# A change to a kernel

A Trainium2 kernel in raw Bass. Each change is traced through the code before it is run; then its result is given, and at the end why.

## The kernel

This version passes the check below. Parts that the changes do not touch are left out, as marked.

~~~python
from contextlib import ExitStack
import numpy as np
import concourse.bass as bass
from concourse import mybir
F32, BF16, I32, U32 = mybir.dt.float32, mybir.dt.bfloat16, mybir.dt.int32, mybir.dt.uint32
ALU = mybir.AluOpType
ACT = mybir.ActivationFunctionType
AX = mybir.AxisListType
P = 128
N, C, EDGES = 3125, 256, 53125
TILES = -(-N // P)
LAST = N - (TILES - 1) * P
PAIRS = -(-EDGES // (2 * P))
ITEMS = PAIRS + TILES - 1
# ... lines 15 to 17 left out
GB = PAIRS // 2
# ... lines 19 to 21 left out
HID = 1024
EXPERTS = 8
# ... lines 24 to 28 left out
        self.eng, self.sem, self.base, self.local, self.per, self.start, self.turns = eng, sem, 0, 0, None, 0, 0
# ... lines 30 to 47 left out
def apart(ph, eng):
    eng.sem_inc(ph.passes, 1)
def ready(t, slots=2):
    return t + slots + 1
def free(t):
    return t + 1
def sweep(eng, n, step):
    with eng.Fori(0, n // 2) as i:
# ... lines 56 to 59 left out
def staggered(eng, n, steps, order=None):
# ... lines 61 to 69 left out
    with eng.Fori(0, (n - depth) // 2) as i:
# ... lines 71 to 74 left out
        turn(done, r, n - done)
def ringed(eng, n, ring, steps):
    assert n % ring == 0
    depth = len(steps) - 1
    steps = [s if s else (lambda t, r, i: None) for s in steps]
    def turn(base, i, r, limit):
        for j, step in enumerate(steps):
            d = r + depth - j
            if d >= 0 and d < limit:
                step(base + d, d % ring, i + d // ring)
    for r in range(-depth, 0):
        turn(0, 0, r, n)
    with eng.Fori(0, n // ring - 1) as i:
        for r in range(ring):
            turn(i * ring, i, r, n)
    for r in range(ring):
        turn(n - ring, n // ring - 1, r, ring)
class Kit:
# ... lines 93 to 99 stand in the diff
        self.iota_row = sb("iota_row", [P, 256], F32)
        self.iota_p = sb("iota_p", [P, 1], F32)
        self.x = sb("x", [P, TILES, C], F32)
        self.h = sb("h", [P, TILES, TABW], F32)
        self.acc = sb("acc", [P, TILES, ACCW], F32)
        self.item_tile = sb("item_tile", [1, ITEMS + 8], I32)
        self.src_of = sb("src_of", [P, SUBP], I32)
        self.dst_in = sb("dst_in", [P, SUBP], F32)
        self.src_hi = sb("src_hi", [P, SUBP], F32)
        self.is_last = sb("is_last", [P, SUBP], F32)
        self.dst_rows = dram("dst_rows", [SUBP, P], BF16)
        self.src_rows = dram("src_rows", [SUBP, P], BF16)
        self.key_rows = dram("key_rows", [SUBP + 1, P], F32)
        self.off_rows = dram("off_rows", [SUBP, P], F32)
        self.kv_table = dram("kv_table", [TILES * P, 512], F32)
        self.h_table = dram("h_table", [TILES * P, TABW], F32)
        self.h_table3 = dram("h_table3", [TILES * P, 257], F32)
        self.routed_in = dram("routed_in", [SLOTS_X * P, C], F32)
        self.routed_out = dram("routed_out", [SLOTS_X * P, C], F32)
    def sb(self, name, shape, dt):
        return self.ctx.enter_context(self.nc.sbuf_tensor(name, shape, dt))
    def dram(self, name, shape, dt):
        return self.nc.dram_tensor(name, shape, dt, kind="Internal").ap()
class Phase:
    def __init__(self, k, name):
        self.k, self.name, self.ctx, self.sems = k, name, ExitStack(), []
# ... lines 126 to 128 left out
    def __exit__(self, *a):
        self.ctx.__exit__(*a)
        self.k.nc.clear_and_free_semaphores(self.sems)
        self.k.nc.all_engine_barrier()
    def sem(self, name):
        self.sems.append(self.k.nc.alloc_semaphore(name=f"{self.name}_{name}"))
        return self.sems[-1]
    def sb(self, name, shape, dt=F32):
        return self.ctx.enter_context(self.k.nc.sbuf_tensor(f"{self.name}_{name}", shape, dt))
    def block(self):
        return self.ctx.enter_context(self.k.nc.Block())
def wide(row):
    return row.rearrange("(a c) -> a c", a=1).to_broadcast([P, row.shape[0]])
def phase_constants(k, rstd, shift):
    nc = k.nc
    with Phase(k, "const") as ph:
        cleared, base, link = ph.sem("cleared"), ph.sem("base"), ph.sem("link")
# ... lines 146 to 149 left out
        def _(pool):
            nc.gpsimd.memset(k.x[:, TILES - 1, :], 0.0).then_inc(cleared, 1)
            nc.gpsimd.iota(k.iota_row[:], pattern=[[1, 256]], base=0, channel_multiplier=0,
# ... lines 153 to 156 left out
        def _(dve):
# ... lines 158 to 161 left out
            v.tensor_scalar(k.ident[:], k.iota_row[:, 0:P], k.iota_p[:, 0:1], None, ALU.is_equal)
            v.tensor_scalar(k.before[:], k.iota_row[:, 0:P], k.iota_p[:, 0:1], None, ALU.is_gt)
# ... lines 164 to 171 left out
        def _(sp):
# ... lines 173 to 176 left out
            sp.wait_ge(cleared, 1)
            sp.dma_start(k.x[0:LAST, TILES - 1, :], k.ins["x"][(TILES - 1) * P:N, :]).then_inc(loaded[-1], 16)
            sp.wait_ge(loaded[-1], 32)
def phase_items(k):
    nc = k.nc
    tail = EDGES - (PAIRS - 1) * 2 * P
    with Phase(k, "items") as ph:
# ... lines 184 to 231 left out
        def _(pe):
            pe.wait_ge(fed, 1)
            for b in range(2):
                mm = nc.tensor.matmul(k.ps[0][0:TILES - 1, 0:1], passed[0:GB, b, :], k.ones[0:GB, 0:1],
                                      start=(b == 0), stop=(b == 1))
            mm.then_inc(made, 1)
            pe.wait_ge(fed, 2)
            nc.tensor.matmul(k.ps[1][:, 0:ITEMS], k.ones[0:TILES - 1, :], stepped[0:TILES - 1, :], start=True, stop=True)
            for b, (k0, m) in enumerate(kb):
                mm = nc.tensor.matmul(k.ps[2 + b][0:m, 0:1], stepped[0:TILES - 1, k0:k0 + m], k.ones[0:TILES - 1, 0:1],
                                      start=True, stop=True)
            mm.then_inc(made, 1)
            pe.wait_ge(fed, 3)
            for a, arr in enumerate((dst, src)):
                for s in range(2):
                    for b in range(2):
                        mm = nc.tensor.matmul(k.ps[4 + 2 * a + s][:, 0:ITEMS], arr[0:GB, b, s * P:(s + 1) * P],
                                              sel[0:GB, b, :], start=(b == 0), stop=(b == 1))
            mm.then_inc(made, 1)
            pe.wait_ge(fed, 4)
            for a, arr in enumerate((dst, src)):
                for q, (k0, m) in enumerate(kb):
                    for b in range(2):
                        mm = nc.tensor.matmul(k.ps[[0, 1][a]][0:m, q * 256:q * 256 + 256], sel[0:GB, b, k0:k0 + m],
                                              arr[0:GB, b, :], start=(b == 0), stop=(b == 1))
            mm.then_inc(made, 1)
        @block.vector
        def _(dve):
# ... lines 260 to 269 left out
            for b in range(2):
                last = v.tensor_scalar(passed[:, b, :], lim[:], dst[:, b, 255:256], None, ALU.is_gt)
# ... lines 272 to 356 left out
def phase_dense(k, name, kb, outs, stage, per_stage, evac, per_evac, loads=(), sb=(), stores=(), exps=None, evac_act=None, ahead=None):
    nc = k.nc
    with Phase(k, name) as ph:
        ph.buf = {n: ph.sb(n, shape, dt) for n, shape, dt in sb}
# ... lines 361 to 366 left out
        ph.capped, ph.exped, ph.summed, ph.divided = (ph.sem(s) for s in ("capped", "exped", "summed", "divided"))
# ... lines 368 to 372 left out
        def _(sp):
            for dst, src in loads:
                sp.dma_start(ph.buf[dst][:] if isinstance(dst, str) else dst, src).then_inc(loaded, 16)
            for last, dst, src in stores:
                sp.wait_ge(taken, ready(last))
                if evac_act:
                    sp.wait_ge(act_taken, ready(last))
# ... lines 380 to 385 left out
        def _(dve):
# ... lines 387 to 392 left out
            def stage_step(t, slot):
                dve.wait_ge(turned, free(t))
# ... lines 395 to 397 left out
            def evac_step(t, slot):
                dve.wait_ge(made, ready(t))
# ... lines 400 to 409 left out
        def _(act):
            act.sem_inc(copied, 2)
            def copy_step(t, slot):
                act.wait_ge(turned, ready(t))
                act.wait_ge(made, free(t))
                nc.scalar.copy(turned_tile[:, slot, :], pst[slot][:, 0:kb * P]).then_inc(copied, 1)
            def exp_step(t, slot):
                act.wait_ge(ph.capped, t + 1)
                act.activation(ph.buf[exps][:, slot, :], ph.buf[exps][:, slot, :], ACT.Exp).then_inc(ph.exped, 1)
            def evac_step(t, slot):
                act.wait_ge(made, ready(t))
# ... lines 421 to 425 left out
        def _(pe):
# ... lines 427 to 430 left out
            def turn_step(t, slot):
                pe.wait_ge(staged, ready(t))
                pe.wait_ge(copied, free(t))
                for b in range(kb):
                    mm = nc.tensor.transpose(pst[slot][:, b * P:(b + 1) * P], staged_tile[:, slot, b * P:(b + 1) * P],
                                             k.ident[:])
                mm.then_inc(turned, 1)
            def product_step(t, slot):
                pe.wait_ge(copied, ready(t))
                pe.wait_ge(taken, free(t))
                if evac_act:
                    pe.wait_ge(act_taken, free(t))
                for j, (w, width) in enumerate(outs):
                    wt = ph.buf[w] if isinstance(w, str) else w
                    for b in range(kb):
                        mm = nc.tensor.matmul(pso[slot][j][:, 0:width], turned_tile[:, slot, b * P:(b + 1) * P],
                                              wt[:, b, 0:width], start=(b == 0), stop=(b == kb - 1))
                mm.then_inc(made, 1)
# ... lines 449 to 456 left out
def row(buf, t, a, b):
    return buf[:, bass.ds(t, 1), a:b].rearrange("p a c -> p (a c)")
# ... lines 459 to 471 left out
        sb=[("wq", [P, 2, C], F32), ("wkv", [P, 2, 2 * C], F32), ("bq", [P, C], F32), ("bkv", [P, 2 * C], F32)],
# ... lines 473 to 475 left out
def load_batches(sp, used, credits, tables, row_in, between=lambda: None):
    def load(b, slot):
        for table, tile in tables:
            sp.dma_start(tile[:, slot, :], item_rows(table, 4 * b, 4)).then_inc(row_in[slot], 16)
# ... lines 480 to 483 left out
        for slot in range(2):
            sp.wait_ge(used, i * 8 + (4 * slot + 4 + credits))
            load(2 * i + (2 + slot), slot)
def phase_attention_edges(k):
    nc = k.nc
    RING = 8
    S = 4
    W = C + HEADS0
    with Phase(k, "edges0") as ph:
        rows = ph.sb("rows", [P, RING, 2, 2 * C])
        index = ph.sb("index", [P, RING, 2], I32)
# ... lines 495 to 497 left out
        hot = ph.sb("hot", [P, S, 2 * P])
# ... lines 499 to 504 left out
        cleared, consts, indexed = ph.sem("cleared"), ph.sem("consts"), ph.sem("indexed")
        gathered = [ph.sem(f"gathered{r}") for r in range(RING)]
        row_in = [ph.sem(f"row_in{s}") for s in range(2)]
        hot_t_made, q_made, multiplied, reduced, clipped, exped, hot_made, weighted, summed, added = (
# ... lines 509 to 523 left out
        def _(pool):
            def gather(t, r, i):
                pool.wait_ge(indexed, t + 1)
                apart(ph, pool)
                for s in range(2):
                    nc.gpsimd.indirect_dma_start(rows[:, r, s, :], None, k.kv_table,
                                                 bass.IndirectOffsetOnAxis(ap=index[:, r, s:s + 1], axis=0)
                                                 ).then_inc(gathered[r], 16)
                if isinstance(t, int) and t == 1:
                    nc.gpsimd.memset(k.acc[:, :, 0:W], 0.0).then_inc(cleared, 1)
# ... lines 534 to 539 left out
        def _(act):
# ... lines 541 to 543 left out
            def one_hot_t(t, r, i):
                act.wait_ge(row_in[r // 4], (i + 1) * 16)
                act.wait_ge(q_made, free(t))
# ... lines 547 to 551 left out
            def exps(t, r, i):
                act.wait_ge(clipped, ready(t, S))
                act.wait_ge(summed, free(t))
                act.activation(out_rows[:, r % S, :, C:W], score[:, r % S, :].rearrange("p (s h) -> p s h", s=2),
                               ACT.Exp).then_inc(exped, 1)
            def one_hot(t, r, i):
                for s in range(2):
                    last = act.activation(hot[:, r % S, s * P:(s + 1) * P], k.iota_row[:, 0:P], ACT.Abs,
                                          bias=k.dst_in[:, bass.ds(2 * t + s, 1)], scale=-1.0)
                last.then_inc(link_h, 1)
# ... lines 562 to 571 left out
        def _(pe):
            pe.sem_inc(q_made, S)
            pe.sem_inc(summed, S)
            def q_of_edges(t, r, i):
                n = pe.value_load(k.item_tile[0:1, bass.ds(t, 1)], min_val=0, max_val=TILES - 1)
                pe.wait_ge(hot_t_made, ready(t, S))
                pe.wait_ge(multiplied, free(t))
                for s in range(2):
                    mm = nc.tensor.matmul(psq[r % S][:, s * C:(s + 1) * C], hot_t[:, r % S, s * P:(s + 1) * P],
                                          row(k.h, n, 0, C), start=True, stop=True)
                mm.then_inc(q_made, 1)
            def sums(t, r, i):
                pe.wait_ge(weighted, ready(t, S))
                pe.wait_ge(exped, ready(t, S))
                pe.wait_ge(hot_made, ready(t, S))
                pe.wait_ge(added, free(t))
                for s in range(2):
                    mm = nc.tensor.matmul(pso[r % S][:, 0:W], hot[:, r % S, s * P:(s + 1) * P], out_rows[:, r % S, s, :],
                                          start=(s == 0), stop=(s == 1))
                mm.then_inc(summed, 1)
            ringed(pe, ITEMS, RING, [q_of_edges, None, None, None, None, sums])
        @block.vector
        def _(dve):
# ... lines 595 to 597 left out
            v.tensor_scalar(minus_p[:], k.iota_p[:], -1.0, None, ALU.mult).then_inc(consts, 1)
            for s in (multiplied, reduced, clipped, weighted, added):
                dve.sem_inc(s, S)
            def stage_index(t, r):
                v.tensor_copy(index[:, r, :], k.src_of[:, bass.ds(2 * t, 2)]).then_inc(indexed, 1)
            def multiply(t, r, i):
                dve.wait_ge(gathered[r], (i + 1) * 32)
                dve.wait_ge(q_made, ready(t, S))
                dve.wait_ge(reduced, t + S - 1)
                v.tensor_tensor(prod[:, r % 2, :], psq[r % S][:, 0:2 * C], rows[:, r, :, 0:C], ALU.mult).then_inc(multiplied, 1)
            def reduce(t, r, i):
                dve.wait_ge(multiplied, ready(t, S))
                dve.wait_ge(exped, free(t))
                v.tensor_reduce(score[:, r % S, :], prod[:, r % 2, :].rearrange("p (g d) -> p g d", d=HD0), AX.X, ALU.add
                                ).then_inc(reduced, 1)
            def clip(t, r, i):
                dve.wait_ge(reduced, ready(t, S))
                v.tensor_scalar(score[:, r % S, :], score[:, r % S, :], 10.0, -10.0, ALU.min, ALU.max).then_inc(clipped, 1)
            def weigh(t, r, i):
                dve.wait_ge(summed, free(t))
                dve.wait_ge(exped, ready(t, S))
                e = out_rows[:, r % S, :, C:W].rearrange("p s (h o) -> p s h o", o=1).to_broadcast([P, 2, HEADS0, HD0])
                v.tensor_tensor(out_rows[:, r % S, :, 0:C].rearrange("p s (h d) -> p s h d", d=HD0),
                                rows[:, r, :, C:2 * C].rearrange("p s (h d) -> p s h d", d=HD0), e, ALU.mult
                                ).then_inc(weighted, 1)
            def add(t, r, i):
                n = dve.value_load(k.item_tile[0:1, bass.ds(t, 1)], min_val=0, max_val=TILES - 1)
                dve.wait_ge(weighted, ready(t, S))
                stage_index(t + RING, r)
                dve.wait_ge(summed, ready(t, S))
                dve.wait_ge(cleared, 1)
                dve.wait_ge(added, t + S)
                v.tensor_tensor(row(k.acc, n, 0, W), row(k.acc, n, 0, W), pso[r % S][:, 0:W], ALU.add
                                ).then_inc(added, 1)
# ... lines 632 to 659 left out
        self.rows, self.turned = ph.sb("rows", [P, 2, C]), ph.sb("turned", [P, 2, 2, P])
# ... lines 661 to 666 left out
def ffn_tensor(k, f, pe, n, wait_rows, wait_up, wait_down, multi):
# ... lines 668 to 672 left out
    def turn(t, slot):
        wait_rows(pe, t, slot)
        pe.wait_ge(f.copies, free(t))
        for b in range(2):
            mm = nc.tensor.transpose(pst[slot][:, b * P:(b + 1) * P], f.rows[:, slot, b:C:2], k.ident[:])
        mm.then_inc(f.turns, 1)
    def up(t, slot):
        wait_up(pe, t, slot)
        pe.wait_ge(f.copies, ready(t))
        pe.wait_ge(f.gelus, free(t))
        w = slot if multi else 0
        for j in range(HID // P):
            for b in range(2):
                mm = nc.tensor.matmul(psh[slot][j // 4][:, (j % 4) * P:(j % 4 + 1) * P], f.w1[:, w, b, j:HID:HID // P],
                                      f.turned[:, slot, b, :], start=(b == 0), stop=(b == 1))
        mm.then_inc(f.ups, 1)
    def down(t, slot):
        wait_down(pe, t, slot)
        pe.wait_ge(f.gelus, ready(t))
        pe.wait_ge(f.taken, free(t))
        w = slot if multi else 0
        for j in range(HID // P):
            mm = nc.tensor.matmul(pso[slot][:, 0:C], f.hidden[:, slot, j, :], f.w2[:, w, j, :],
                                  start=(j == 0), stop=(j == HID // P - 1))
        mm.then_inc(f.downs, 1)
    staggered(pe, n, [turn, up, down])
def turned_copy(k, f, dve, wait_up, multi, affine):
    v = k.nc.vector
    dve.sem_inc(f.copies, 2)
    def copy(t, slot):
        w = slot if multi else 0
        wait_up(dve, t, slot)
        dve.wait_ge(f.turns, ready(t))
        dve.wait_ge(f.ups, free(t))
        ps = k.ps[slot]
        if affine:
            for b in range(2):
                last = v.tensor_scalar(f.turned[:, slot, b, :], ps[:, b * P:(b + 1) * P], f.g[:, w, b:b + 1],
                                       f.b[:, w, b:b + 1], ALU.mult, ALU.add)
        else:
            last = v.tensor_copy(f.turned[:, slot, :, :], ps[:, 0:2 * P].rearrange("p (b n) -> p b n", b=2))
        last.then_inc(f.copies, 1)
    return copy
def ffn_scalar(k, f, act, n, wait_up, multi):
    act.sem_inc(f.gelus, 2)
    def gelu(t, slot):
        w = slot if multi else 0
        wait_up(act, t, slot)
        act.wait_ge(f.ups, ready(t))
        act.wait_ge(f.downs, free(t))
        for j in range(HID // P):
            last = act.activation(f.hidden[:, slot, j, :], k.ps[2 + 2 * slot + j // 4][:, (j % 4) * P:(j % 4 + 1) * P],
                                  ACT.Gelu, bias=f.b1[:, w, j:j + 1])
        last.then_inc(f.gelus, 1)
    act.activation(f.warm[:], k.ones[:, 0:1], ACT.Gelu)
    sweep(act, n, gelu)
def phase_node_ffn(k, rstd, shift):
    nc, a = k.nc, k.ins
    with Phase(k, "ffn0") as ph:
# ... lines 732 to 746 left out
        def _(pe):
            pe.wait_ge(f.weights_in, 16 * len(loads))
            ffn_tensor(k, f, pe, TILES, lambda e, t, s: e.wait_ge(f.rows_ready, ready(t)),
# ... lines 750 to 755 left out
        def _(dve):
# ... lines 757 to 761 left out
            def stage(t, slot):
                dve.wait_ge(f.turns, free(t))
                v.tensor_scalar(f.rows[:, slot, :], row(k.h, t, 0, C), rstd[:, bass.ds(t, 1)], shift[:, bass.ds(t, 1)],
                                ALU.mult, ALU.add).then_inc(f.rows_ready, 1)
            def take(t, slot):
                c.at(t)
                c(v.tensor_tensor(part[:, slot, :], row(k.h, t, 0, C), f.b2[:, 0, :], ALU.add))
                dve.wait_ge(f.downs, ready(t))
                c(v.tensor_tensor(part[:, slot, :], part[:, slot, :], k.ps[6 + slot][:, 0:C], ALU.add))
                v.tensor_tensor(row(k.x, t, 0, C), row(k.x, t, 0, C), part[:, slot, :], ALU.add).then_inc(f.taken, 1)
            staggered(dve, TILES, [stage, turned_copy(k, f, dve, lambda e, t, s: None, False, True), None, take])
class Route:
    def __init__(self, k, ctx, name):
        def sb(n, shape, dt):
            return ctx.enter_context(k.nc.sbuf_tensor(f"{name}_{n}", shape, dt))
# ... lines 777 to 780 left out
def phase_gate(k, name, r, wg, bg, rstd, shift):
    nc = k.nc
    def stage(ph, t, slot, dst, c):
        for d in (row(k.h, t, 0, C), dst):
            last = nc.vector.tensor_scalar(d, row(k.x, t, 0, C), rstd[:, bass.ds(t, 1)], shift[:, bass.ds(t, 1)],
# ... lines 786 to 792 left out
def phase_route(k, name, r):
    nc = k.nc
    TE = TILES * EXPERTS
    with Phase(k, name) as ph:
        hot = ph.sb("hot", [P, 2, TILES, EXPERTS])
# ... lines 798 to 882 left out
def phase_experts(k, name, r, prefix, norm):
# ... lines 884 to 887 left out
    with Phase(k, name) as ph:
# ... lines 889 to 900 left out
        def _(sp):
            def expert(t):
                return sp.value_load(r.expert[0:1, bass.ds(t, 1)], min_val=0, max_val=EXPERTS - 1)
            def load_rows(t, slot):
                sp.wait_ge(f.turns, free(t))
                sp.dma_start(f.rows[:, slot, :], k.routed_in[bass.ds(t * P, P), :]).then_inc(f.rows_in[slot], 16)
            def load_up(t, slot):
                n, s = expert(t), f.up_in[slot]
                sp.wait_ge(f.gelus, free(t))
                sp.dma_start(f.w1[:, slot], w["W1"][bass.ds(n, 1)].rearrange("a (p b) n -> p (a b) n", b=2)).then_inc(s, 16)
                sp.dma_start(f.b1[:, slot, :], w["b1"][bass.ds(n, 1)].rearrange("a (p j) -> p (a j)", p=P)).then_inc(s, 16)
                if norm:
                    for tile, n_ in ((f.g, "ln_g"), (f.b, "ln_b")):
                        sp.dma_start(tile[:, slot, :], w[n_][bass.ds(n, 1)].rearrange("a (p b) -> p (a b)", b=2)).then_inc(s, 16)
            def load_down(t, slot):
                n, s = expert(t), f.down_in[slot]
                sp.wait_ge(f.taken, free(t))
                sp.dma_start(f.w2[:, slot], w["W2"][bass.ds(n, 1)].rearrange("a (p j) n -> p (a j) n", p=P)).then_inc(s, 16)
                sp.dma_start(f.b2[:, slot, :], w["b2"][bass.ds(n, 1)].to_broadcast([P, C])).then_inc(s, 16)
# ... lines 920 to 927 left out
        def _(dve):
            dve.sem_inc(f.taken, 2)
            def take(t, slot):
                down_there(dve, t, slot)
                dve.wait_ge(f.downs, ready(t))
                dve.wait_ge(drained, free(t))
# ... lines 934 to 936 left out
        def _(pool):
            pool.sem_inc(drained, 2)
            def store(t, slot):
                pool.wait_ge(f.taken, ready(t))
                pool.dma_start(k.routed_out[bass.ds(t * P, P), :], result[:, slot, :]).then_inc(stored, 16)
# ... lines 942 to 944 left out
def phase_combine(k, name, r, rstd, shift, last):
    nc = k.nc
    RING = 8
    with Phase(k, name) as ph:
        got = ph.sb("got", [P, RING, C])
        gathered = [ph.sem(f"gathered{i}") for i in range(RING)]
        added, link, stored = ph.sem("added"), ph.sem("link"), ph.sem("stored")
# ... lines 952 to 955 left out
        def _(pool):
            for i, (t, j) in enumerate(steps):
                m_ = P if t < TILES - 1 else LAST
                if i >= RING:
                    pool.wait_ge(added, i - RING + 1)
                nc.gpsimd.indirect_dma_start(got[0:m_, i % RING, :], None, k.routed_out,
                                             bass.IndirectOffsetOnAxis(ap=r.place[0:m_, t, j:j + 1], axis=0)
                                             ).then_inc(gathered[i % RING], 16)
        @block.vector
        def _(dve):
            v, c = nc.vector, Chain(dve, link)
            for i, (t, j) in enumerate(steps):
                m_ = P if t < TILES - 1 else LAST
                dve.wait_ge(gathered[i % RING], 16 * (i // RING + 1))
                if i:
                    dve.wait_ge(added, i)
                v.scalar_tensor_tensor(k.x[0:m_, t, :], got[0:m_, i % RING, :], r.share[0:m_, t, j:j + 1], k.x[0:m_, t, :],
                                       ALU.mult, ALU.add).then_inc(added, 1)
                if m and t % 5 == 4 and j == 1:
                    dve.wait_ge(added, i + 1)
# ... lines 976 to 983 left out
        def _(sp):
            if last:
                for g in range(TILES // 5):
                    n = 5 if g < TILES // 5 - 1 else 4
                    sp.wait_ge(added, 2 * (5 * g + n))
                    sp.dma_start(k.out[5 * g * P:(5 * g + n) * P, :].rearrange("(t p) c -> p t c", p=P),
                                 k.x[:, 5 * g:5 * g + n, :]).then_inc(stored, 16)
                sp.wait_ge(added, 2 * TILES)
# ... lines 992 to 1000 left out
class Spans:
    def __init__(self, k, ctx):
        def sb(n, shape):
            return ctx.enter_context(k.nc.sbuf_tensor(f"span_{n}", shape, BF16))
# ... lines 1005 to 1012 left out
def phase_spans(k, s, layers):
# ... lines 1014 to 1023 left out
    with Phase(k, "spans") as ph:
# ... lines 1025 to 1048 left out
        def _(dve):
            v, c = nc.vector, Chain(dve, link)
            dve.wait_ge(loaded, 16 * (2 + BLK + 8))
            def penalty(dst, flag):
                c(v.tensor_scalar(dst, flag, 1.0, BIG, ALU.subtract, ALU.mult))
            c(v.memset(same[:, :, 0:1], 0.0))
            c(v.tensor_tensor(same[:, :, 1:P], key[:, :, 1:P], key[:, :, 0:P - 1], ALU.is_equal))
            penalty(s.prev[:], same[:])
            c(v.tensor_tensor(same[:, :, 0:P - 1], key[:, :, 1:P], key[:, :, 0:P - 1], ALU.is_equal))
            c(v.memset(same[:, :, P - 1:P], 0.0))
            penalty(s.next[:], same[:])
            c(v.tensor_tensor(same[:, :, P - 1], key[:, :, P - 1], first_next[:], ALU.is_equal))
            c(v.tensor_scalar(same[:], same[:], -1.0, 1.0, ALU.mult, ALU.add))
            c(v.tensor_scalar(low[:], off[:], 0.0, None, ALU.is_ge))
            c(v.tensor_scalar(off[:], off[:], float(P), None, ALU.is_lt))
            c(v.tensor_tensor(low[:], low[:], off[:], ALU.mult))
            penalty(s.in_item[:], low[:])
            c(v.tensor_tensor(same[:], same[:], low[:], ALU.mult))
            dve.sem_inc(flagged, 1)
            for b in range(BLK):
                c(v.tensor_scalar(off[:, b, :], key[:, b, :], key[:, b, 0:1], None, ALU.is_equal))
                c(v.tensor_scalar(low[:, b, :], key[:, b, :], key[:, b, P - 1:P], None, ALU.is_equal))
            penalty(s.head[:], off[:])
            penalty(s.tail[:], low[:])
            c(v.tensor_tensor(s.carry[:, 1:SUBP + 1], first[:, 1:SUBP + 1], last_[:, 0:SUBP], ALU.is_equal))
# ... lines 1074 to 1076 left out
            c(v.tensor_tensor(first[:], first[:], last_[:], ALU.is_equal))
# ... lines 1078 to 1082 left out
            dve.wait_ge(w_loaded, 48 * len(parts))
            for w, (vec, _), wa, wt, av in parts:
                heads, width = vec.shape
                for b in range(wt.shape[1]):
                    for i in range(2):
                        p = prod[:, 0, 0:heads * width]
                        c(v.tensor_tensor(p, wt[:, b, :], av[:, i, :], ALU.mult))
                        c(v.tensor_reduce(wa[:, b, i * heads:(i + 1) * heads], p.rearrange("p (h d) -> p h d", d=width), AX.X, ALU.add))
        @block.tensor
        def _(pe):
            pe.wait_ge(flagged, 1)
            for b in range(BLK):
                mm = nc.tensor.transpose(k.ps[0][:, b * P:(b + 1) * P], same[:, b, :], k.ident[:])
            mm.then_inc(turned, 1)
class Gat:
    def __init__(self, buf, n, heads, width, table):
        self.n, self.H, self.D, self.table = n, heads, width, table
        self.W = heads * (width + 1)
# ... lines 1101 to 1108 stand in the diff
    @staticmethod
    def buffers(k, ctx, heads):
        shapes = {"of_node": [P, 2 * heads, TILES], "of_src": [P, heads, SUBP], "shared": [P, max(2 * heads * SUBP, 8 * ACCW)],
                  "last_max": [P, SUBS, heads + 1], "own": [P, heads, TILES], "inv": [P, heads, TILES]}
        return {n: ctx.enter_context(k.nc.sbuf_tensor(f"gat_{n}", s, F32)) for n, s in shapes.items()}
def phase_gat_dense(k, g, kb, w, wa, ahead, stage, sb, loads):
    nc = k.nc
    H, D = g.H, g.D
    def node(t):
        return k.h[:, bass.ds(t, 1), 0:g.W].rearrange("p a (h d) -> p (a h) d", d=D + 1)
    def evac(ph, t, slot, ps, c):
        v = nc.vector
        apart(ph, c.eng)
        v.tensor_copy(node(t)[:, :, D], k.ones[:, 0:H])
        return v.tensor_copy(g.of_node[:, :, bass.ds(t, 1)].rearrange("p h a -> p (h a)"), ps[1][:, 0:2 * H])
    def evac_act(t, ps):
        return nc.scalar.copy(node(t)[:, :, 0:D], ps[0][:, 0:H * D].rearrange("p (h d) -> p h d", d=D))
    phase_dense(k, f"gat{g.n}", kb, [("w", H * D), (wa, 2 * H)], stage, 0, evac, 0,
                sb=sb + [("w", [P, kb, H * D], F32)], loads=loads + [("w", weights(w))],
                exps="neg" if ahead else None, evac_act=evac_act, ahead=ahead,
                stores=tile_stores(g.table, k.h, g.W))
def phase_gat_scores(k, g):
    nc, H = k.nc, g.H
    RING = 8
    HT = H * TILES
    with Phase(k, f"gat{g.n}_scores") as ph:
        rows = ph.sb("rows", [P, 2, 2, 4 * 256], BF16)
        hot = ph.sb("hot", [P, 4, 2, 256], BF16)
# ... lines 1137 to 1147 left out
        def _(sp):
            load_batches(sp, hots, 4, [(k.src_rows, rows[:, 0]), (k.dst_rows, rows[:, 1])], row_in)
        @block.gpsimd
        def _(pool):
            pool.sem_inc(chosen, 4)
            pool.wait_ge(cut, 1)
            def choose(t, r, i):
                n = pool.value_load(k.item_tile[0:1, bass.ds(t, 1)], min_val=0, max_val=TILES - 1)
                pool.wait_ge(made, free(t))
                apart(ph, pool)
                nc.gpsimd.tensor_copy(of_item[:, r % 4, :, :],
                                      parts[:].rearrange("p c (h t) -> p c h t", t=TILES)[:, :, :, bass.ds(n, 1)]
                                      .rearrange("p c h a -> p c (h a)")).then_inc(chosen, 1)
            ringed(pool, ITEMS, RING, [choose])
        @block.tensor
        def _(pe):
            pe.sem_inc(made, 4)
            pe.wait_ge(cut, 1)
            def products(t, r, i):
                slot = r % 4
                pe.wait_ge(hots, ready(t, 4))
                pe.wait_ge(chosen, ready(t, 4))
                pe.wait_ge(masked, free(t))
                pe.wait_ge(dst_taken, free(t))
                for s in range(2):
                    for p in range(3):
                        nc.tensor.matmul(bank[slot][:, s * HT:(s + 1) * HT], hot[:, slot, 0, s * P:(s + 1) * P],
                                         parts[:, p, 0:HT], start=(p == 0), stop=(p == 2))
                for s in range(2):
                    for p in range(3):
                        mm = nc.tensor.matmul(dst_bank[slot][:, s * 2 * H:(s + 1) * 2 * H],
                                              hot[:, slot, 1, s * P:(s + 1) * P],
                                              of_item[:, slot, p, :], start=(p == 0), stop=(p == 2))
                mm.then_inc(made, 1)
            ringed(pe, ITEMS, RING, [products])
        @block.scalar
        def _(act):
            act.sem_inc(dst_taken, 4)
            def take(t, r, i):
                act.wait_ge(made, ready(t, 4))
                act.copy(g.of_dst[:, :, bass.ds(2 * t, 2)],
                         dst_bank[r % 4][:, 0:4 * H].rearrange("p (s h) -> p h s", s=2)).then_inc(dst_taken, 1)
            ringed(act, ITEMS, RING, [take])
        @block.vector
        def _(dve):
# ... lines 1193 to 1196 left out
            v.memset(g.of_src[:, :, SUBS:SUBP], 0.0)
# ... lines 1198 to 1204 left out
            def one_hots(t, r, i):
                dve.wait_ge(row_in[r // 4], (i + 1) * 32)
                dve.wait_ge(made, free(t))
                if r % 4 == 0:
                    v.tensor_tensor(tile_hot[:, r // 4], k.iota_row[:, 0:TILES].rearrange("p (a n) -> p a n", a=1).to_broadcast([P, 8, TILES]),
                                    k.src_hi[:, bass.ds(2 * t, 8)].rearrange("p (s a) -> p s a", a=1).to_broadcast([P, 8, TILES]),
                                    ALU.is_equal)
                v.tensor_scalar(hot[:, r % 4, :, :], rows[:, :, r // 4, r % 4 * 256:(r % 4 + 1) * 256], k.iota_p[:, 0:1], None,
                                ALU.is_equal).then_inc(hots, 1)
            def mask(t, r, i):
                dve.wait_ge(hots, ready(t, 4))
                dve.wait_ge(made, ready(t, 4))
                dve.wait_ge(picks, free(t))
                v.tensor_tensor(picked[:, r % 2], bank[r % 4][:, 0:2 * HT].rearrange("p (s h n) -> p s h n", s=2, h=H),
                                tile_hot[:, r // 4, r % 4 * 2:r % 4 * 2 + 2].rearrange("p s (a n) -> p s a n", a=1).to_broadcast([P, 2, H, TILES]), ALU.mult
                                ).then_inc(masked, 1)
            def pick(t, r, i):
                dve.wait_ge(masked, ready(t, 4))
                v.tensor_reduce(g.of_src[:, :, bass.ds(2 * t, 2)].rearrange("p h s -> p s h"), picked[:, r % 2], AX.X, ALU.add
                                ).then_inc(picks, 1)
            ringed(dve, ITEMS, RING, [one_hots, None, mask, pick])
def phase_gat_softmax(k, g, s):
    nc, H = k.nc, g.H
    with Phase(k, f"gat{g.n}_softmax") as ph:
# ... lines 1229 to 1237 left out
        def _(pe):
            for h in range(H):
                for b in range(BLK):
                    mm = nc.tensor.transpose(k.ps[h][:, b * P:(b + 1) * P], g.of_src[:, h, b * P:(b + 1) * P], k.ident[:])
                mm.then_inc(turned, 1)
            for way, (data, col) in enumerate(((run, P - 1), (back, 0))):
                pe.wait_ge(scanned, way + 1)
                for b in range(BLK):
                    mm = nc.tensor.transpose(k.ps[4][0:H, b * P:(b + 1) * P], data[:, :, b, col], k.ident[:])
                mm.then_inc(ends_in, 1)
                pe.wait_ge(carried, way + 1)
                for b in range(BLK):
                    mm = nc.tensor.transpose(k.ps[5][:, b * H:(b + 1) * H], into[0:H, b * P:(b + 1) * P], k.ident[0:H, 0:H])
                mm.then_inc(cins, 1)
            pe.wait_ge(passed, 1)
            for h in range(H):
                for b in range(BLK):
                    mm = nc.tensor.transpose(k.ps[h][:, b * P:(b + 1) * P], back[:, h, b, :], k.ident[:])
                mm.then_inc(back_out, 1)
        @block.gpsimd
        def _(pool):
            nc.gpsimd.memset(k.acc[:, :, 0:g.W + H + 1], 0.0)
        @block.scalar
        def _(act):
            act.wait_ge(shifted, 1)
            act.activation(g.of_src[:], z, ACT.Exp).then_inc(exped, 1)
        @block.vector
        def _(dve):
            v, c = nc.vector, Chain(dve, link)
            def flat(a):
                return a.rearrange("p b e -> p (b e)")
            for h in range(H):
                dve.wait_ge(turned, h + 1)
                c(v.tensor_tensor(flat(back[:, h]), k.ps[h][:, 0:SUBP], flat(s.in_item[:]), ALU.add))
                c.mark(v.tensor_tensor_scan(flat(run[:, h]), flat(s.prev[:]), flat(back[:, h]), -BIG, ALU.add, ALU.max))
            c.wait()
            dve.sem_inc(scanned, 1)
            dve.wait_ge(ends_in, 1)
            c(v.tensor_tensor_scan(ends[0:H, :], s.down[0:H, :], k.ps[4][0:H, 0:SUBP], -BIG, ALU.add, ALU.max))
            c.mark(v.memset(into[0:H, 0:1], -BIG))
            c(v.tensor_tensor(into[0:H, 1:SUBP], ends[0:H, 0:SUBP - 1], s.carry[0:H, 1:SUBP], ALU.add))
            dve.sem_inc(carried, 1)
            dve.wait_ge(cins, 1)
# ... lines 1281 to 1297 left out
            c(v.tensor_copy(cin[:], k.ps[5][:, 0:BLK * H].rearrange("p (b h) -> p b h", h=H)))
            for h in range(H):
                for b in range(BLK):
                    c.mark(v.scalar_tensor_tensor(back[:, h, b, :], s.tail[:, b, :], cin[:, b, h:h + 1], back[:, h, b, :],
                                                  ALU.add, ALU.max))
            c.wait()
            dve.sem_inc(passed, 1)
            top, al_s, al_d = run[:].rearrange("p h b e -> p h (b e)"), g.of_dst[:, 0:H, :], g.of_dst[:, H:2 * H, :]
            for h in range(H):
                dve.wait_ge(back_out, h + 1)
                c(v.tensor_tensor(top[:, h, :], k.ps[h][:, 0:SUBP], al_s[:, h, :], ALU.max))
                c(v.tensor_tensor(g.last_max[:, :, h], top[:, h, 0:SUBS], k.is_last[:, 0:SUBS], ALU.mult))
            c(v.tensor_copy(g.last_max[:, :, H], k.is_last[:, 0:SUBS]))
            c(v.tensor_tensor(top, top, al_d, ALU.add))
            c(v.scalar_tensor_tensor(top, top, 0.2, top, ALU.mult, ALU.max))
            c(v.tensor_tensor(z, g.of_src[:], al_d, ALU.add))
            c(v.scalar_tensor_tensor(z, z, 0.2, z, ALU.mult, ALU.max))
            c(v.tensor_tensor(z, z, top, ALU.subtract))
# ... lines 1316 to 1414 stand in the diff
        alone = ph.sb("alone", [P, 1, TILES])
        top, e = (ph.sb(n, [P, 4, TILES])[:, 0:H, :] for n in ("top", "e"))
        link, shifted, exped = ph.sem("link"), ph.sem("shifted"), ph.sem("exped")
        block = ph.block()
        @block.scalar
        def _(act):
            act.wait_ge(shifted, 1)
            act.activation(g.own[:], e, ACT.Exp).then_inc(exped, 1)
        @block.vector
        def _(dve):
            v, c = nc.vector, Chain(dve, link)
            acc = k.acc[:].rearrange("p t w -> p w t")
            al_s, al_d = g.of_node[:, 0:H, :], g.of_node[:, H:2 * H, :]
            c(v.tensor_scalar(alone[:], acc[:, g.W + H:g.W + H + 1, :], -1.0, 1.0, ALU.mult, ALU.add))
            c(v.tensor_tensor(top, al_s, alone[:].to_broadcast([P, H, TILES]), ALU.mult))
            c(v.tensor_tensor(top, top, acc[:, g.W:g.W + H, :], ALU.add))
            c(v.tensor_tensor(top, top, al_s, ALU.max))
            c(v.tensor_tensor(top, top, al_d, ALU.add))
            c(v.scalar_tensor_tensor(top, top, 0.2, top, ALU.mult, ALU.max))
            c(v.tensor_tensor(e, al_s, al_d, ALU.add))
            c(v.scalar_tensor_tensor(e, e, 0.2, e, ALU.mult, ALU.max))
# ... lines 1436 to 1438 left out
            c(v.tensor_tensor(top, g.own[:], acc[:, D:g.W:D + 1, :], ALU.add))
            c(v.tensor_scalar(top, top, 1e-16, None, ALU.add))
            v.reciprocal(g.inv[:], top)
def stage_attended(k, g):
    nc, H, D = k.nc, g.H, g.D
    def stage(ph, t, slot, dst, c):
        v, part = nc.vector, ph.buf["part"]
        for h in range(H):
            a, b = h * (D + 1), h * (D + 1) + D
            c.mark(v.scalar_tensor_tensor(part[:, slot, h * D:(h + 1) * D], row(k.h, t, a, b), g.own[:, h, bass.ds(t, 1)],
                                          row(k.acc, t, a, b), ALU.mult, ALU.add))
        c.wait()
        for h in range(H):
            last = v.scalar_tensor_tensor(dst[:, h * D:(h + 1) * D], part[:, slot, h * D:(h + 1) * D], g.inv[:, h, bass.ds(t, 1)],
                                          ph.buf["bias"][:, h * D:(h + 1) * D], ALU.mult, ALU.add)
        return last
    return stage
def elu_attended(k, g):
    nc, H, D = k.nc, g.H, g.D
    v = nc.vector
    def add_own(ph, t, slot):
        for h in range(H):
            a, b = h * (D + 1), h * (D + 1) + D
            last = v.scalar_tensor_tensor(ph.buf["part"][:, slot, h * D:(h + 1) * D], row(k.h, t, a, b), g.own[:, h, bass.ds(t, 1)],
                                          row(k.acc, t, a, b), ALU.mult, ALU.add)
        last.then_inc(ph.summed, 1)
    def divide(ph, t, slot):
        part = ph.buf["part"][:, slot, :]
        ph.dve.wait_ge(ph.summed, t + 1)
        for h in range(H):
            cols = slice(h * D, (h + 1) * D)
            last = v.scalar_tensor_tensor(part[:, cols], part[:, cols], g.inv[:, h, bass.ds(t, 1)],
                                          ph.buf["bias"][:, cols], ALU.mult, ALU.add)
        last.then_inc(ph.divided, 1)
        ph.dve.wait_ge(ph.divided, 2 * t + 1)
        v.tensor_scalar(ph.buf["neg"][:, slot, :], part, 0.0, None, ALU.min).then_inc(ph.capped, 1)
        v.tensor_scalar(part, part, 0.0, -1.0, ALU.max, ALU.add).then_inc(ph.divided, 1)
    def stage(ph, t, slot, dst, c):
        c.eng.wait_ge(ph.divided, 2 * t + 2)
        c.eng.wait_ge(ph.exped, t + 1)
        return v.tensor_tensor(dst, ph.buf["part"][:, slot, :], ph.buf["neg"][:, slot, :], ALU.add)
# ... lines 1480 to 1506 left out
def attention_layers(k, rstd, shift):
    a = k.ins
    heads, width = a["L1_gnn_a_src1"].shape
    with ExitStack() as ctx:
        s = Spans(k, ctx)
        buf = Gat.buffers(k, ctx, heads)
# ... lines 1513 to 1518 left out
        ahead, stage, sb, loads, kb = None, stage_normed(k, k.x, rstd, shift), [], [], C // P
        for n, H, D, table in ((1, heads, width, k.h_table), (2, heads, width, k.h_table), (3, 1, C, k.h_table3)):
# ... lines 1521 to 1571 left out
~~~

## The check

Each version is built for the chip and then run in the instruction-level simulator with its race detector on. The run must end, and the outputs must be finite and agree with the reference within bounds. A version can fail by a data race, a semaphore race, a deadlock, NaN or inf, wrong values, a read of memory that it has not written, or a refusal by the build. The simulator fills memory that was never written with NaN and refuses most reads of bytes that still belong to an earlier tile.

## Change 1, to the kernel above

~~~diff
--- before.py
+++ after.py
@@ -93,7 +93,8 @@
     def __init__(self, nc, ctx, ins, out):
         self.nc, self.ctx, self.ins, self.out = nc, ctx, ins, out
         sb, dram = self.sb, self.dram
-        self.ps = [ctx.enter_context(nc.psum_tensor(f"ps{i}", [P, 512], F32)) for i in range(8)]
+        self.psum = ctx.enter_context(nc.psum_tensor("ps", [P, 8, 512], F32))
+        self.ps = [self.psum[:, i, :] for i in range(8)]
         self.ident = sb("ident", [P, P], F32)
         self.ones = sb("ones", [P, P], F32)
         self.before = sb("before", [P, P], F32)
@@ -1101,8 +1102,8 @@
         self.of_node = buf["of_node"][:, 0:2 * heads, :]
         self.of_src = buf["of_src"][:, 0:heads, :]
         self.of_dst = buf["shared"][:, 0:2 * heads * SUBP].rearrange("p (h e) -> p h e", e=SUBP)
-        ring = 8 if heads == 1 else 4
-        self.rows = buf["shared"][:, 0:ring * 2 * self.W].rearrange("p (r s w) -> p r s w", s=2, w=self.W)
+        self.ring = 8 if heads == 1 else 4
+        self.rows = buf["shared"][:, 0:self.ring * 2 * self.W].rearrange("p (r s w) -> p r s w", s=2, w=self.W)
         self.last_max = buf["last_max"][:, :, 0:heads + 1]
         self.own = buf["own"][:, 0:heads, :]
         self.inv = buf["inv"][:, 0:heads, :]
@@ -1316,99 +1317,90 @@
             v.tensor_scalar(z, z, 0.0, None, ALU.min).then_inc(shifted, 1)
 def phase_gat_edges(k, g):
     nc, H, D = k.nc, g.H, g.D
-    S = 4
-    RING = 2 * S if H == 1 else S
-    by_act = H * 3 // 4
-    lo_heads = max(1, H // 2)
-    A = lo_heads * (D + 1)
-    B = g.W - A + H + 1
+    RING, S, BATCH = g.ring, 4, 4
+    FULL = g.W + H + 1
+    PIECES = 2 if FULL > 512 else 1
+    PIECE = -(-FULL // PIECES)
+    by_act = H // 2
+    by_dve = H - by_act
     with Phase(k, f"gat{g.n}_edges") as ph:
-        rows = [g.rows[:, r] for r in range(RING)]
-        index = ph.sb("index", [P, RING, 2], I32)
-        hot = ph.sb("hot", [P, S, 2, H + 1, P])
-        indexed = ph.sem("indexed")
+        heavy = ph.sb("heavy", [P, S, 2, PIECES * PIECE])
+        hot = ph.sb("hot", [P, 2, 2 * BATCH, P])
         gathered = [ph.sem(f"gathered{r}") for r in range(RING)]
-        bare, weighed, scaled, summed, added = (ph.sem(n) for n in ("bare", "weighed", "scaled", "summed", "added"))
-        psa, psb = k.ps[0:S], k.ps[S:2 * S]
+        marked, weighed, scaled, summed, added, cleared = (
+            ph.sem(n) for n in ("marked", "weighed", "scaled", "summed", "added", "cleared"))
         block = ph.block()
+        def heads(tile, h0, h1):
+            return tile[:, :, h0 * (D + 1):h1 * (D + 1)].rearrange("p s (h d) -> p s h d", d=D + 1)
         @block.gpsimd
         def _(pool):
-            with pool.Fori(0, ITEMS // RING) as i:
-                for r in range(RING):
-                    pool.wait_ge(indexed, i * RING + r + 1)
-                    apart(ph, pool)
-                    for s in range(2):
-                        nc.gpsimd.indirect_dma_start(rows[r][:, s, :], None, g.table,
-                                                     bass.IndirectOffsetOnAxis(ap=index[:, r, s:s + 1], axis=0)
-                                                     ).then_inc(gathered[r], 16)
+            for t in range(ITEMS):
+                r = t % RING
+                if t >= RING:
+                    pool.wait_ge(weighed, t - RING + 1)
+                    if by_act:
+                        pool.wait_ge(scaled, t - RING + 1)
+                for s in range(2):
+                    nc.gpsimd.indirect_dma_start(g.rows[:, r, s, :], None, g.table,
+                                                 bass.IndirectOffsetOnAxis(ap=k.src_of[:, 2 * t + s:2 * t + s + 1], axis=0)
+                                                 ).then_inc(gathered[r], 16)
         @block.scalar
         def _(act):
-            act.sem_inc(scaled, S)
             def scale(t, r, i):
                 slot = r % S
-                act.wait_ge(bare, ready(t, S))
                 act.wait_ge(summed, free(t))
+                last = act.copy(heavy[:, slot, :, g.W:FULL], g.last_max[:, bass.ds(2 * t, 2), :])
+                if by_act:
+                    act.wait_ge(gathered[r], (i + 1) * 32)
                 for s in range(2):
-                    for h in range(H - by_act, H):
-                        last = act.mul(hot[:, slot, s, h, :], hot[:, slot, s, H, :],
-                                       g.of_src[:, h, bass.ds(2 * t + s, 1)])
+                    for h in range(by_dve, H):
+                        cols = slice(h * (D + 1), (h + 1) * (D + 1))
+                        last = act.mul(heavy[:, slot, s, cols], g.rows[:, r, s, cols], g.of_src[:, h, bass.ds(2 * t + s, 1)])
                 last.then_inc(scaled, 1)
-            if by_act:
-                ringed(act, ITEMS, RING, [scale])
+            act.wait_ge(cleared, 1)
+            ringed(act, ITEMS, RING, [scale])
         @block.tensor
         def _(pe):
             pe.sem_inc(summed, S)
             def sums(t, r, i):
                 slot = r % S
-                pe.wait_ge(gathered[r], (i + 1) * 32)
-                pe.wait_ge(weighed, ready(t, S))
-                if by_act:
-                    pe.wait_ge(scaled, ready(t, S))
+                if r % BATCH == 0:
+                    pe.wait_ge(marked, i * (RING // BATCH) + r // BATCH + 1)
+                pe.wait_ge(weighed, t + 1)
+                pe.wait_ge(scaled, t + 1)
                 pe.wait_ge(added, free(t))
-                for h in range(H):
-                    out = psa[slot][:, h * (D + 1):(h + 1) * (D + 1)] if h < lo_heads else \
-                        psb[slot][:, (h - lo_heads) * (D + 1):(h - lo_heads + 1) * (D + 1)]
+                for q in range(PIECES):
                     for s in range(2):
-                        nc.tensor.matmul(out, hot[:, slot, s, h, :], rows[r][:, s, h * (D + 1):(h + 1) * (D + 1)],
-                                         start=(s == 0), stop=(s == 1))
-                for s in range(2):
-                    mm = nc.tensor.matmul(psb[slot][:, B - H - 1:B], hot[:, slot, s, H, :],
-                                          g.last_max[:, bass.ds(2 * t + s, 1), :].rearrange("p a h -> p (a h)"),
-                                          start=(s == 0), stop=(s == 1))
+                        mm = nc.tensor.matmul(k.ps[2 * slot + q][:, 0:PIECE], hot[:, r // BATCH % 2, r % BATCH * 2 + s, :],
+                                              heavy[:, slot, s, q * PIECE:(q + 1) * PIECE], start=(s == 0), stop=(s == 1))
                 mm.then_inc(summed, 1)
             ringed(pe, ITEMS, RING, [sums])
         @block.vector
         def _(dve):
             v = nc.vector
-            for n in (bare, weighed, added):
-                dve.sem_inc(n, S)
-            def stage_index(t, r):
-                v.tensor_copy(index[:, r, :], k.src_of[:, bass.ds(2 * t, 2)]).then_inc(indexed, 1)
-            def one_hots(t, r, i):
+            v.memset(heavy[:, :, :, FULL - 1:PIECES * PIECE], 0.0).then_inc(cleared, 1)
+            dve.wait_ge(cleared, 1)
+            dve.sem_inc(added, S)
+            def weigh(t, r, i):
                 slot = r % S
                 dve.wait_ge(summed, free(t))
-                dve.wait_ge(scaled, free(t)) if by_act else None
-                for s in range(2):
-                    last = v.tensor_scalar(hot[:, slot, s, H, :], k.iota_row[:, 0:P], k.dst_in[:, bass.ds(2 * t + s, 1)],
-                                           None, ALU.is_equal)
-                last.then_inc(bare, 1)
-                for s in range(2):
-                    for h in range(H - by_act):
-                        last = v.tensor_scalar(hot[:, slot, s, h, :], k.iota_row[:, 0:P], k.dst_in[:, bass.ds(2 * t + s, 1)],
-                                               g.of_src[:, h, bass.ds(2 * t + s, 1)], ALU.is_equal, ALU.mult)
-                last.then_inc(weighed, 1)
+                if r % BATCH == 0:
+                    v.tensor_tensor(hot[:, r // BATCH % 2],
+                                    k.iota_row[:, 0:P].rearrange("p (a n) -> p a n", a=1).to_broadcast([P, 2 * BATCH, P]),
+                                    k.dst_in[:, bass.ds(2 * t, 2 * BATCH)].rearrange("p (s a) -> p s a", a=1).to_broadcast([P, 2 * BATCH, P]),
+                                    ALU.is_equal).then_inc(marked, 1)
+                dve.wait_ge(gathered[r], (i + 1) * 32)
+                alpha = g.of_src[:, 0:by_dve, bass.ds(2 * t, 2)].rearrange("p h (s o) -> p s h o", o=1)
+                v.tensor_tensor(heads(heavy[:, slot], 0, by_dve), heads(g.rows[:, r], 0, by_dve),
+                                alpha.to_broadcast([P, 2, by_dve, D + 1]), ALU.mult).then_inc(weighed, 1)
             def add(t, r, i):
                 slot = r % S
                 n = dve.value_load(k.item_tile[0:1, bass.ds(t, 1)], min_val=0, max_val=TILES - 1)
                 dve.wait_ge(summed, ready(t, S))
-                stage_index(t + RING, r)
                 dve.wait_ge(added, t + S)
-                v.tensor_tensor(row(k.acc, n, 0, A), row(k.acc, n, 0, A), psa[slot][:, 0:A], ALU.add)
-                v.tensor_tensor(row(k.acc, n, A, A + B), row(k.acc, n, A, A + B), psb[slot][:, 0:B], ALU.add
-                                ).then_inc(added, 1)
-            for r in range(RING):
-                stage_index(r, r)
-            ringed(dve, ITEMS, RING, [one_hots, None, add])
+                acc = k.acc[:, bass.ds(n, 1), 0:PIECES * PIECE].rearrange("p a (q c) -> p (a q) c", q=PIECES)
+                v.tensor_tensor(acc, acc, k.psum[:, 2 * slot:2 * slot + PIECES, 0:PIECE], ALU.add).then_inc(added, 1)
+            ringed(dve, ITEMS, RING, [weigh, None, add])
 def phase_gat_nodes(k, g):
     nc, H, D = k.nc, g.H, g.D
     with Phase(k, f"gat{g.n}_nodes") as ph:
~~~

### Trace

1. Hunks in order.
 - Kit: eight PSUM tensors become one `psum` of `[P, 8, 512]`; `k.ps[i]` becomes a view of bank i.
 - Gat: the local `ring` becomes `self.ring` (8 for one head, else 4); `rows` keeps its shape.
 - `phase_gat_edges` constants: `S = BATCH = 4`, `FULL`, `PIECES`, `PIECE`; `by_act = H // 2`.
 - Buffers: `index` goes; `heavy` `[P, 4, 2, PIECES*PIECE]` is new; `hot` becomes `[P, 2, 8, P]`, two slots of one-hots for four items each. Semaphores `indexed` and `bare` go; `marked` and `cleared` arrive.
 - Pool: unrolled gathers reading `k.src_of`, gated by `weighed` and `scaled`.
 - Act: copies `last_max` and scales the upper heads into `heavy`.
 - PE: `PIECES * 2` matmuls per item into banks `2*slot + q`.
 - DVE: `memset` of the pad, a batched one-hot, `weigh`, and one `add` over both banks.

2. Sizes. TILES = 25, PAIRS = 208, ITEMS = 232. The constants `ACCW` and `TABW` are on lines left out, and the value of the head width is not printed. The buffer `shared` has `max(2 * heads * SUBP, 8 * ACCW)` columns; the one-head layer slices 8 * 2 * 257 = 4112 from it. `k.ps[h][:, 0:SUBP]` holds SUBP to 512, and `top` has 4 head rows, so 2 * heads * SUBP is at most 4096 and ACCW must be at least 514. This fits H = 4, D = 128: W = 516, FULL = 521, PIECES = 2, PIECE = 261. The ring of 4 depends only on more than one head. The one-head layer has FULL = 259 and one piece.

3. PSUM views. Each bank is 512 fp32 = 2 KiB, and `psum[:, i, :]` starts at bank i. Slot s uses banks 2s and 2s+1, and a piece of 261 columns stays inside one bank. Each `start=True` therefore clears a bank that holds no other open group. The DVE `add` has one PSUM input and one SBUF input, which the Trainium skill's PSUM page allows. No conflict appears here: PE waits `added` at `free(t)`, so the reader of that slot has finished.

4. Gathers. Is a row slot overwritten while it is being read? For t = 4 the Pool waits `weighed` >= 1 and, with `by_act` = 2, `scaled` >= 1. Neither semaphore has credits now, so these are real completions of item 0 on DVE and Act. PE no longer reads `g.rows`. For the last trip, t = 231, both waits are for 228, item 227. The gather counts are 32 per pass; a second pass on a semaphore starts only after both readers waited on the first. `k.src_of` columns end at 463, and its bytes come from an earlier phase. The row slots close.

5. `heavy`. The memset covers columns 520 and 521, Act waits `cleared` before rewriting 516 to 520, and DVE waits `cleared` before its first `weigh`. DVE writes heads 0 and 1, Act heads 2 and 3 and the tail, so the column sets are disjoint. For reuse at t = 4, both wait `summed` >= 5, of which 4 are credits: item 0 is complete, and it used slot 0. PE waits `weighed` and `scaled` at t + 1. `heavy` has four slots, so it is ordered.

6. `hot`. The slot index is `hot[:, r // BATCH % 2]`. With RING = 8, r = 0 gives slot 0 and r = 4 gives slot 1. With RING = 4, r runs 0 to 3, so `r // 4 % 2` is always 0. In the four-head layers slot 1 is never used, and every batch of four items overwrites the same 8 * 128 columns. Does any wait protect the previous batch?

7. Trace for RING = 4. `ringed(dve, ITEMS, RING, [weigh, None, add])` has depth 2, so DVE issues weigh(0), weigh(1), weigh(2), add(0), weigh(3), add(1), then weigh(4). At weigh(4), r = 0, so the one-hot write into slot 0 happens there. The gate in front is `dve.wait_ge(summed, free(t))`, that is `summed` >= 5, meaning item 0's matmuls are done. The preceding add(1) waited `ready(1, 4)` = 6, meaning item 1's are done. Nothing yet demands items 2 and 3.

8. PE side. sums(2) reads `hot[:, 0, 4]` and `hot[:, 0, 5]`; sums(3) reads `hot[:, 0, 6]` and `hot[:, 0, 7]`. sums(3) waits `weighed` >= 4, `scaled` >= 4 and `added` >= 4, the last met by credits alone. It may be waiting on Act's `scaled` when DVE has already reached weigh(4). Could the `marked` wait help? It is `i + 1` at r = 0 and orders the write before sums(4), not the older reads before the write. The gather wait comes after the one-hot instruction, so it protects nothing either; gather 4 in any case needs only item 0 weighed and scaled.

9. In the steady state at t = 4i, DVE has passed `summed` for items up to t - 3, while t - 2 and t - 1 can still be reading the one-hots. This recurs at each batch, up to t = 228 after items 226 and 227. No semaphore path joins those reads to the write, so the detector has an unordered read and write on every such batch, whatever the timing. If the write really lands first, items 2 and 3 would also be summed through item 6's and 7's destinations.

10. One-head layer. RING = 8: weigh(8) rewrites slot 0, last read by item 3, and add(5) has waited for `summed` of item 5. This layer is clean on `hot`; the batch read at t = 228 takes `dst_in` columns 456 to 463, in range.

11. `add` width. `k.acc[:, ds(n, 1), 0:522]` is read and written when PIECES = 2. The only printed clear for these layers is `memset(k.acc[:, :, 0:g.W + H + 1], 0.0)`, columns 0 to 520. Column 521 has no printed writer; the edges0 memset covers only `C + HEADS0` columns. Whether ACCW reaches 522, or another line writes that column, lies in lines left out. A second suspicion stands: a read of an unwritten pad, or a slice past the tensor. Its value would reach no printed consumer, since the nodes phase reads up to `g.W + H`.

12. Space: `heavy` 16,704 bytes plus `hot` 8,192 against the old `hot` 20,480 and `index` 32, a growth of 4,384 bytes per partition. The total cannot be formed.

13. Weighing. The overwrite of the single live `hot` slot while PE may be reading it for the two preceding items follows from printed lines in the four-head layers and is unordered on every schedule. The pad column of `acc` depends on unseen constants, though add(0) is issued earlier than weigh(4). The forecast is a data race on `hot` between the DVE one-hot write and the PE matmuls.

Verdict before the run: it fails with a data race (chance of passing: 4 in 100).

### Result

The version read memory that it had not written, or went out of bounds.

~~~text
RuntimeError: Attempt to read data for sbuf tensor acc (id: 13) accessed memory that's partially uninitialized
~~~

## Trying a fix

Step 11 found it: `acc` in the message is `k.acc`, whose columns 0:522 `add` reads while the softmax clear stops at 520. The clear must cover column 521. Steps 6 to 9's `hot` race also needs a cure: an eight-item turn, so both slots alternate while `g.rows` keeps four.

~~~diff
--- before.py
+++ after.py
@@ -1258,5 +1258,5 @@
         @block.gpsimd
         def _(pool):
-            nc.gpsimd.memset(k.acc[:, :, 0:g.W + H + 1], 0.0)
+            nc.gpsimd.memset(k.acc[:], 0.0)
         @block.scalar
         def _(act):
@@ -1318,5 +1318,5 @@
 def phase_gat_edges(k, g):
     nc, H, D = k.nc, g.H, g.D
-    RING, S, BATCH = g.ring, 4, 4
+    RING, S, BATCH = 8, 4, 4
     FULL = g.W + H + 1
     PIECES = 2 if FULL > 512 else 1
@@ -1337,10 +1337,10 @@
             for t in range(ITEMS):
                 r = t % RING
-                if t >= RING:
-                    pool.wait_ge(weighed, t - RING + 1)
+                if t >= g.ring:
+                    pool.wait_ge(weighed, t - g.ring + 1)
                     if by_act:
-                        pool.wait_ge(scaled, t - RING + 1)
+                        pool.wait_ge(scaled, t - g.ring + 1)
                 for s in range(2):
-                    nc.gpsimd.indirect_dma_start(g.rows[:, r, s, :], None, g.table,
+                    nc.gpsimd.indirect_dma_start(g.rows[:, r % g.ring, s, :], None, g.table,
                                                  bass.IndirectOffsetOnAxis(ap=k.src_of[:, 2 * t + s:2 * t + s + 1], axis=0)
                                                  ).then_inc(gathered[r], 16)
@@ -1356,5 +1356,5 @@
                     for h in range(by_dve, H):
                         cols = slice(h * (D + 1), (h + 1) * (D + 1))
-                        last = act.mul(heavy[:, slot, s, cols], g.rows[:, r, s, cols], g.of_src[:, h, bass.ds(2 * t + s, 1)])
+                        last = act.mul(heavy[:, slot, s, cols], g.rows[:, r % g.ring, s, cols], g.of_src[:, h, bass.ds(2 * t + s, 1)])
                 last.then_inc(scaled, 1)
             act.wait_ge(cleared, 1)
@@ -1392,5 +1392,5 @@
                 dve.wait_ge(gathered[r], (i + 1) * 32)
                 alpha = g.of_src[:, 0:by_dve, bass.ds(2 * t, 2)].rearrange("p h (s o) -> p s h o", o=1)
-                v.tensor_tensor(heads(heavy[:, slot], 0, by_dve), heads(g.rows[:, r], 0, by_dve),
+                v.tensor_tensor(heads(heavy[:, slot], 0, by_dve), heads(g.rows[:, r % g.ring], 0, by_dve),
                                 alpha.to_broadcast([P, 2, by_dve, D + 1]), ALU.mult).then_inc(weighed, 1)
             def add(t, r, i):
~~~

The whole of `acc` is cleared before `add` reads it. With `RING` 8, `weigh(8)` rewrites `hot` slot 0 after `summed` >= 9, so item 4 is done, beyond its last reader, item 3. ITEMS = 232 divides by 8, and row reuse still waits for item t - 4. Each gather semaphore counts 32 per eight items. No buffer grows. The remaining risk is a fault hidden behind the early stop, perhaps a semaphore race on the uncredited counts. Chance of passing: 80 in 100.

The patched version passed the check.

The run confirms that the patched version passes, which supports the cause of the stop; it was not run on a chip. The unwritten read is cured, though `k.acc[:]` clears all ACCW columns, a left-out width, where 522 are needed. The eight-item turn adds no wait and keeps both `hot` slots in use, so nothing of the change is given up. No run tested the clear or the `hot` hunks alone, so neither is proven separately.

## Why change 1 failed

The rule is the check's own: a DVE instruction's read of SBUF bytes never written fails, whether or not the value is used later. The replaced code read `A + B` = 258 + 263 = 521 columns, exactly the width that the old memset clears.

On a chip this column would hold stale data plus the zero that `heavy`'s pad contributes. The printed consumers stop at `g.W + H`, so only the checker objects (not run).

The trace in hindsight. Step 11 found the column, with the right numbers, then left it open with a reserve about other lines and "Its value would reach no printed consumer". That remark does not help, because the check objects to the read itself. Step 13 set it aside because it "depends on unseen constants", though step 2 had already worked out two pieces of 261. It even noted that "add(0) is issued earlier than weigh(4)", and still ranked the race first.

The race in steps 6 to 9 holds by the code, but the first run stopped without reporting it, and no run tested it alone; the patched version removes it together with the unwritten read.

To carry over. When a change rounds an in-place accumulation up to equal pieces, compare the rounded width with the width that the existing clear covers: the simulator refuses an unwritten pad even if nothing uses its value. Of two faults whose instructions stand in one engine's queue, expect the earlier one to stop the run, and still mend the later one.
